# A change to a kernel

A Trainium2 kernel in raw Bass. Each change is traced through the code before it is run; then its result is given, and at the end why.

## The inputs

From the reference program:

~~~python
kernel_name = 'mk_prb_d1_jaxref_r4_c3cc49'
_drawn_inputs = setup_inputs
def setup_inputs(seed: int=0):
    np.random.seed(seed)
    _w = jnp.asarray
    def _L0_attn_setup():
        import jax, jax.numpy as jnp
        import numpy as np
        N_HEAD = 16
        N_EMBED = 512
        N_BLOCK = 512
        THETA = 10000.0
        def _rope_cos_sin(n_head, head_dim):
            freqs = THETA ** (-(jnp.arange(0, head_dim, 2, dtype=jnp.float32) / head_dim))
            t = jnp.arange(n_head, dtype=jnp.float32)
            ang = jnp.outer(t, freqs)
            return (jnp.cos(ang)[None, :, None, :], jnp.sin(ang)[None, :, None, :])
        def _apply_rope(x, cos, sin):
            B, H, T, hd = x.shape
            xp = x.reshape(B, H, T, hd // 2, 2)
            a, b = (xp[..., 0], xp[..., 1])
            out = jnp.stack([a * cos - b * sin, a * sin + b * cos], axis=-1)
            return out.reshape(B, H, T, hd)
        key = jax.random.key(seed)
        ks = jax.random.split(key, 5)
        E = N_EMBED
        x = jax.random.normal(ks[0], (2, 512, E), dtype=jnp.float32)
        s = 1.0 / np.sqrt(E)
        w_attn = jax.random.normal(ks[1], (E, 3 * E), dtype=jnp.float32) * s
        b_attn = jnp.zeros((3 * E,), dtype=jnp.float32)
        w_proj = jax.random.normal(ks[2], (E, E), dtype=jnp.float32) * s
        b_proj = jnp.zeros((E,), dtype=jnp.float32)
        return {'x': x, 'w_attn': w_attn, 'b_attn': b_attn, 'w_proj': w_proj, 'b_proj': b_proj}
    _L0_attn_in = _L0_attn_setup()
    def _L0_ffn_setup():
        import jax, jax.numpy as jnp
        import numpy as np
        TOP_K = 2
        key = jax.random.key(seed)
        k1, k2, k3, k4 = jax.random.split(key, 4)
        B, S, H, I, E = (2, 256, 512, 352, 8)
        hidden_states = jax.random.normal(k1, (B, S, H), dtype=jnp.float32)
        gate_w = jax.random.normal(k2, (E, H), dtype=jnp.float32) * (1.0 / np.sqrt(H))
        w1 = jax.random.normal(k3, (E, 2 * I, H), dtype=jnp.float32) * (1.0 / np.sqrt(H))
        w2 = jax.random.normal(k4, (E, H, I), dtype=jnp.float32) * (1.0 / np.sqrt(I))
        return {'hidden_states': hidden_states, 'gate_w': gate_w, 'w1': w1, 'w2': w2}
    _L0_ffn_in = _L0_ffn_setup()
    _d = {'L0_attn_x': _L0_attn_in['x'], 'L0_attn_w_attn': _L0_attn_in['w_attn'], 'L0_attn_b_attn': _L0_attn_in['b_attn'], 'L0_attn_w_proj': _L0_attn_in['w_proj'], 'L0_attn_b_proj': _L0_attn_in['b_proj'], 'L0_ffn_gate_w': _L0_ffn_in['gate_w'], 'L0_ffn_w1': _L0_ffn_in['w1'], 'L0_ffn_w2': _L0_ffn_in['w2']}
    _x0 = _d['L0_attn_x']
    _d['L0_attn_x'] = jax.random.normal(jax.random.fold_in(jax.random.key(seed), 1), (2, 1024, 512), dtype=_x0.dtype)
    del _x0
    return _d
def setup_inputs(seed=0):
    import zlib
    import numpy as np
    out = dict(_drawn_inputs(seed))
    spreads = {'L0_attn_b_attn': (0.0, 0.8), 'L0_attn_b_proj': (0.0, 0.1)}
    factors = {}
    for name, (base, spread) in spreads.items():
        noise = np.random.default_rng([zlib.crc32(name.encode()), seed]).standard_normal(out[name].shape)
        drawn = base * np.exp(spread * noise) if base else spread * noise
        out[name] = jnp.asarray(drawn.astype(out[name].dtype))
    for name, factor in factors.items():
        out[name] = (out[name] * factor).astype(out[name].dtype)
    return out
~~~

## The kernel

This version passes the check below. Parts that the changes do not touch are left out, as marked.

~~~python
import concourse.bass as bass
from concourse import mybir
from contextlib import ExitStack
F32 = mybir.dt.float32
F32R = mybir.dt.float32r
BF16 = mybir.dt.bfloat16
U32 = mybir.dt.uint32
I32 = mybir.dt.int32
ALU = mybir.AluOpType
ACT = mybir.ActivationFunctionType
AX = mybir.AxisListType
P = 128
B, S, D = 2, 1024, 512
T = B * S
H, HD = 16, 32
DK = D // P
CH = 512
NCH = T // CH
TPC = CH // P
NT = T // P
E, I, TOPK = 8, 352, 2
HG = P // HD
NG = H // HG
QK_TILES = 2 * NG
EPS = 1e-5
SCALE = float(D) ** -0.5
NEG = -3.0e38
SLOT_TILES = T * TOPK // P + E - 1
CLEARS = 5
CLEAR_TILES = -(-SLOT_TILES // (NCH * CLEARS)) * NCH * CLEARS
I_TILES = [(0, 128), (128, 128), (256, 96)]
def as_f32(ap):
    return ap.bitcast(F32)
class Memory:
    def __init__(self, nc, ctx):
        self.nc, self.ctx = nc, ctx
    def sbuf(self, name, shape, dtype):
        return self.ctx.enter_context(self.nc.sbuf_tensor(name, shape, dtype))
    def psum(self, name, shape, dtype=F32):
        return self.ctx.enter_context(self.nc.psum_tensor(name, shape, dtype))
    def sem(self, name):
        return self.ctx.enter_context(self.nc.semaphore(name))
def project_qkv(nc, keep, scratch, x, w_attn, bias_qk, bias_qk_pair, bias_v, gate_t, rope_cos, rope_sin,
                rope_cos_col, rope_sin_col):
    ctx = ExitStack()
    with ctx:
# ... lines 47 to 70 left out
        STG = 4
# ... lines 72 to 92 left out
        CHOICE_LINKS = 11
        RING = 6
        banks = [m.psum(f"bank{i}", [P, CH]) for i in range(RING)]
        USES = DK + 1 + TPC + QK_TILES + 1
        U_GATE, U_V, U_LT, U_QK = DK, DK + 1, DK + 1 + TPC, DK + 2 + TPC
# ... lines 98 to 137 left out
        def _(sp):
            sp.sem_inc(st_ready, QK_TILES)
            for s in st_free:
                sp.sem_inc(s, 32)
            for s in v_free:
                sp.sem_inc(s, 16)
            def load_x(c):
                sp.dma_start(x_raw[:, c * TPC:(c + 1) * TPC, :], x_view[c]).then_inc(x_in[c], 16)
            def load_w(i):
                lo, hi = parts[i]
                sp.dma_start(w_raw[:, :, lo:hi], w_view[:, :, lo:hi]).then_inc(w_in[i], 16)
            load_x(0)
            load_w(1)
            load_w(0)
            sp.wait_ge(x_in[0], 16)
            load_x(1)
            load_w(2)
            for c in range(2, NCH):
                load_x(c)
            with sp.Fori(0, NCH) as c:
                sp.wait_ge(xn_done, (c + 1) * TPC)
                sp.dma_start(x_raw[:, bass.ds(c * TPC, TPC), :], xn[:]).then_inc(xn_stored, 16)
                for a in range(TPC):
                    sp.wait_ge(v_ready, c * TPC + (a + 1))
                    sp.dma_start(v_view[:, bass.ds(c * TPC + a, 1), :], st_v[:, a:a + 1, :]).then_inc(v_free[a], 16)
                for i in range(QK_TILES):
                    sp.wait_ge(st_ready, c * QK_TILES + (i + 1 + QK_TILES))
                    sp.dma_start(qk_hi_view[i, :, bass.ds(c * CH, CH)], as_f32(st_hi[:, i % STG, :])).then_inc(st_free[i % STG], 16)
                    sp.dma_start(qk_lo_view[i, :, bass.ds(c * CH, CH)], as_f32(st_lo[:, i % STG, :])).then_inc(st_free[i % STG], 16)
            for s in st_free:
                sp.wait_ge(s, 32 + 32 * NCH * QK_TILES // STG)
            for s in v_free:
                sp.wait_ge(s, 16 + 16 * NCH)
            sp.wait_ge(cleared, 16 * NCH * CLEARS)
            sp.wait_ge(xn_stored, 16 * NCH)
        @block.gpsimd
        def _(pool):
            nc.gpsimd.iota(iota_e[:], pattern=[[1, E]], base=0, channel_multiplier=0,
                           allow_small_or_imprecise_dtypes=True).then_inc(iota_done, 1)
            pool.wait_ge(iota_done, 1)
            nc.gpsimd.memset(ident[:], 0.0).then_inc(pool_chain, 1)
            pool.wait_ge(pool_chain, 1)
            nc.gpsimd.affine_select(out=ident[:], in_=ident[:], compare_op=ALU.not_equal, fill=1.0, base=0,
                                    pattern=[[-1, P]], channel_multiplier=1).then_inc(ident_done, 1)
            pool.wait_ge(rope_in, 32)
            sign = sin_row[:].rearrange("p (n two) -> p n two", two=2)
            for i, (lo, hi) in enumerate(parts[1:]):
                w = w_raw[:, :, lo:hi]
                pair = w.rearrange("p k (n two) -> p k n two", two=2)
                t = turned[i].rearrange("p k (n two) -> p k n two", two=2)
                pool.wait_ge(w_in[1 + i], 16)
                for k in range(DK):
                    for j in range(2):
                        last = nc.gpsimd.tensor_tensor(t[:, k, :, j], pair[:, k, :, 1 - j], sign[:, :, j], ALU.mult)
                last.then_inc(pool_chain, 1)
                pool.wait_ge(pool_chain, 2 + i)
                for k in range(DK):
                    last = nc.gpsimd.tensor_tensor(w[:, k, :], w[:, k, :], cos_row[:], ALU.mult)
                last.then_inc(turn_done, 1)
            for c in range(1, NCH):
                pool.wait_ge(rstd_done, 2)
                pool.wait_ge(bank_full, (c - 1) * USES + DK)
                pool.wait_ge(xn_stored, c * 16)
                for a in range(TPC):
                    t = c * TPC + a
                    nc.gpsimd.tensor_scalar(xn[:, a, :], x_raw[:, t, :], mean_var[:, t, 0:1], rstd[:, t:t + 1],
                                            ALU.subtract, ALU.mult).then_inc(xn_done, 1)
        @block.scalar
        def _(act):
            act.dma_start(cos_row[:], rope_cos.partition_broadcast(P)).then_inc(rope_in, 16)
            act.dma_start(sin_row[:], rope_sin.partition_broadcast(P)).then_inc(rope_in, 16)
            act.dma_start(gate_raw[:], gate_t.rearrange("(k p) e -> p k e", p=P)).then_inc(gate_in, 16)
            act.dma_start(bias_v_row[:], bias_v.partition_broadcast(P)).then_inc(small_in, 16)
            act.dma_start(small[:, 0, :], bias_qk).then_inc(small_in, 16)
            act.dma_start(small[:, 1, :], bias_qk_pair).then_inc(small_in, 16)
            act.dma_start(small[:, 2, :], rope_cos_col).then_inc(small_in, 16)
            act.dma_start(small[:, 3, :], rope_sin_col).then_inc(small_in, 16)
            act.wait_ge(stats_done, 1)
            act.wait_ge(eps_done, 1)
            nc.scalar.activation(root[:, 0:TPC], mean_var[:, 0:TPC, 1], ACT.Sqrt, bias=eps[:]).then_inc(root_done, 1)
            act.wait_ge(shift_done, 1)
            for a in range(TPC):
                nc.scalar.activation(xn[:, a, :], x_raw[:, a, :], ACT.Identity, bias=shift[:, a:a + 1],
                                     scale=rstd[:, a:a + 1]).then_inc(xn_done, 1)
            act.wait_ge(gate_in, 16)
            nc.scalar.copy(gate_hi[:], gate_raw[:]).then_inc(whi_done, 1)
            act.wait_ge(zeros_done, 1)
            def qk_high(i):
                lo, hi = parts[1 + i]
                act.wait_ge(sum_done, i + 1)
                nc.scalar.copy(w_hi[:, :, lo:hi], w_raw[:, :, lo:hi]).then_inc(wqk_hi_done, 1)
            def chunk(c):
                first = isinstance(c, int)
                for k in range(DK):
                    act.wait_ge(bank_full, c * USES + (k + 1))
                    nc.scalar.copy(xt_hi[:, k, :], banks[k % RING][:]).then_inc(hi_done, 1)
                if first:
                    act.wait_ge(w_in[0], 16)
                    nc.scalar.copy(w_hi[:, :, 2 * D:3 * D], w_raw[:, :, 2 * D:3 * D]).then_inc(whi_done, 1)
                    qk_high(0)
                    act.wait_ge(stats_done, NCH)
                    nc.scalar.activation(root[:, TPC:NT], mean_var[:, TPC:NT, 1], ACT.Sqrt, bias=eps[:]).then_inc(root_done, 1)
                for i in range(QK_TILES):
                    u = U_QK + i
                    act.wait_ge(bank_full, c * USES + (u + 1))
                    act.wait_ge(st_free[i % STG], c * (QK_TILES // STG * 32) + (i // STG + 1) * 32)
                    nc.scalar.activation(st_hi[:, i % STG, :], banks[u % RING][:], ACT.Identity,
                                         bias=bias_rot[:, i:i + 1]).then_inc(hi_done, 1)
                    if i < CLEARS:
                        act.dma_start(clear_rows[bass.ds(c * CLEARS + i, 1)].rearrange("o p j d -> (o p) j d"),
                                      zeros[:].unsqueeze(1).to_broadcast([P, CLEAR_TILES // (NCH * CLEARS), D])).then_inc(cleared, 16)
                    if first and i == 0:
                        qk_high(1)
                    if i == 4:
                        act.wait_ge(shift_ready, c + 1)
                        nc.scalar.activation(expd[:], shifted[:], ACT.Exp).then_inc(expd_done, 1)
            chunk(0)
            with act.Fori(1, NCH) as c:
                chunk(c)
        @block.vector
        def _(dve):
            n = [0]
            def link(ins):
                n[0] += 1
                ins.then_inc(chain, 1)
                dve.wait_ge(chain, n[0])
# ... lines 264 to 283 left out
            def qk_sum(i):
                w = w_raw[:, :, parts[1 + i][0]:parts[1 + i][1]]
                dve.wait_ge(turn_done, i + 1)
                nc.vector.tensor_tensor(w, w, turned[i], ALU.add).then_inc(sum_done, 1)
            def qk_low(i):
                lo, hi = parts[1 + i]
                dve.wait_ge(wqk_hi_done, i + 1)
                nc.vector.tensor_tensor(w_lo[:, :, lo:hi], w_raw[:, :, lo:hi], as_f32(w_hi[:, :, lo:hi]), ALU.subtract).then_inc(wqk_done, 1)
            statistics(0)
            invert(0, TPC, 1)
            nc.vector.scalar_tensor_tensor(shift[:], mean_var[:, 0:TPC, 0], -1.0, rstd[:, 0:TPC],
                                           ALU.mult, ALU.mult).then_inc(shift_done, 1)
            dve.wait_ge(whi_done, 1)
            nc.vector.tensor_tensor(gate_lo[:], gate_raw[:], as_f32(gate_hi[:]), ALU.subtract).then_inc(wlo_done, 1)
            def link_in_chunk(c, number, ins):
                ins.then_inc(choice, 1)
                dve.wait_ge(choice, c * CHOICE_LINKS + (number + 1))
            def per_token(ap):
                return ap.unsqueeze(2).to_broadcast([P, TPC, E])
            def shift_logits(c):
                dve.wait_ge(bank_free, c * (DK + 2) + (DK + 2))
                link_in_chunk(c, 0, nc.vector.tensor_reduce(top1[:], logits[:], AX.X, ALU.max))
                nc.vector.tensor_tensor(shifted[:], logits[:], per_token(top1[:]), ALU.subtract).then_inc(shift_ready, 1)
            def choose(c):
                V = nc.vector
# ... lines 309 to 327 left out
                V.tensor_tensor(keep["both"][:, tiles, :], mask[:, 0], mask[:, 1], ALU.add)
# ... lines 329 to 337 left out
            def chunk(c):
                first = isinstance(c, int)
                HI = DK + QK_TILES
                for k in range(DK):
                    dve.wait_ge(hi_done, c * HI + (k + 1))
                    nc.vector.tensor_tensor(xt_lo[:, k, :], banks[k % RING][:], as_f32(xt_hi[:, k, :]),
                                            ALU.subtract).then_inc(bank_free, 1)
                if first:
                    dve.wait_ge(whi_done, 2)
                    nc.vector.tensor_tensor(w_lo[:, :, 2 * D:3 * D], w_raw[:, :, 2 * D:3 * D], as_f32(w_hi[:, :, 2 * D:3 * D]),
                                            ALU.subtract).then_inc(wlo_done, 1)
                u = U_GATE
# ... lines 350 to 374 left out
                for i in range(QK_TILES):
                    u = U_QK + i
                    dve.wait_ge(hi_done, c * HI + (DK + i + 1))
                    nc.vector.scalar_tensor_tensor(st_lo[:, i % STG, :], banks[u % RING][:], bias_rot[:, i:i + 1],
                                                   as_f32(st_hi[:, i % STG, :]), ALU.add, ALU.subtract).then_inc(st_ready, 1)
                    if first and i == 1:
                        qk_low(1)
# ... lines 382 to 393 left out
            def claim(c, u):
                if u >= RING:
                    sem, per, number = reads[u - RING]
                    pe.wait_ge(sem, c * per + (number + (QK_TILES if sem is st_ready else 0)))
                else:
                    pe.wait_ge(st_ready, c * QK_TILES + (QK_TILES - RING + u + 1))
# ... lines 400 to 440 left out
def route(nc, m, keep, count_banks):
# ... lines 442 to 444 left out
    before = m.sbuf("before", [P, P], BF16)
    ones = m.sbuf("ones16", [P, P], BF16)
    mask, both = keep["mask"], keep["both"]
# ... lines 448 to 451 left out
    base = m.sbuf("base", [P, E], F32)
# ... lines 453 to 456 left out
    owner = m.sbuf("owner", [1, 2, SLOT_TILES], F32)
    consts, pool_chain = m.sem("consts_r"), m.sem("pool_chain_r")
    chain, counted = m.sem("chain_r"), m.sem("counted")
    route_done = m.sem("route_done")
    def pool_part(pool):
        nc.gpsimd.iota(iota_rows[:], pattern=[[P, NT]], base=0, channel_multiplier=0,
                       allow_small_or_imprecise_dtypes=True).then_inc(consts, 1)
        nc.gpsimd.iota(iota_tile[:], pattern=[[1, SLOT_TILES]], base=0, channel_multiplier=0,
                       allow_small_or_imprecise_dtypes=True).then_inc(consts, 1)
        pool.wait_ge(consts, 2)
        nc.gpsimd.memset(ones[:], 1.0).then_inc(consts, 1)
        nc.gpsimd.memset(before[:], 0.0).then_inc(pool_chain, 1)
        pool.wait_ge(pool_chain, 1)
        nc.gpsimd.affine_select(out=before[:], in_=before[:], compare_op=ALU.is_ge, fill=1.0, base=0,
                                pattern=[[-1, P]], channel_multiplier=1).then_inc(consts, 1)
    def pe_part(pe):
        pe.wait_ge(consts, 4)
        rows = both[:].rearrange("p a e -> p (a e)")
        nc.tensor.matmul(rank_ps[:, 0:NT * E], before[:], rows, start=True, stop=True).then_inc(counted, 1)
        nc.tensor.matmul(total_ps[:, 0:NT * E], ones[:], rows, start=True, stop=True).then_inc(counted, 1)
    def dve_part(dve):
        n = [0]
        def link(ins):
            n[0] += 1
            ins.then_inc(chain, 1)
            dve.wait_ge(chain, n[0])
        V = nc.vector
        for b in prefix:
            link(V.memset(b[:, 0:NT // 2, :], 0.0))
        dve.wait_ge(consts, 4)
        dve.wait_ge(counted, 2)
        link(V.tensor_copy(prefix[0][:, NT // 2:, :], total_ps[:, 0:NT * E].rearrange("p (a e) -> p a e", e=E)))
        at, step = 0, 1
# ... lines 490 to 516 left out
def experts(nc, keep, scratch, x, b_proj, w1_t, w2_t):
    ctx = ExitStack()
    with ctx:
# ... lines 520 to 526 left out
        RES = 4
# ... lines 528 to 552 left out
        def run_tiles(engine, tile, start=0):
# ... lines 554 to 559 left out
        def past(i, least):
            return not isinstance(i, int) or i >= least
        def early(i):
            return isinstance(i, int) and i < 2
        @block.sync
        def _(sp):
            def tile(i, r, half):
                if not early(i):
                    sp.wait_ge(turned, i - 1)
                sp.dma_start(rows[:, r:r + 1, :], in_rows[bass.ds(i, 1)].rearrange("a p d -> p a d")).then_inc(rows_in[r], 16)
            tile(0, 0, 0)
            tile(1, 1, 0)
            for a in range(NT):
                if a >= RES:
                    sp.wait_ge(res_done, a - RES + 1)
                sp.dma_start(res[:, a % RES, :], x_rows[a]).then_inc(res_in[a % RES], 16)
            run_tiles(sp, tile, 2)
        @block.gpsimd
        def _(pool):
            nc.gpsimd.memset(ident[:], 0.0).then_inc(pool_chain, 1)
            pool.wait_ge(pool_chain, 1)
            nc.gpsimd.affine_select(out=ident[:], in_=ident[:], compare_op=ALU.not_equal, fill=1.0, base=0,
                                    pattern=[[-1, P]], channel_multiplier=1).then_inc(ident_done, 1)
            pool.wait_ge(bp_in, 16)
            for a in range(NT):
                pool.wait_ge(res_in[a % RES], 16 * (a // RES + 1))
                nc.gpsimd.tensor_tensor(res[:, a % RES, :], res[:, a % RES, :], bp[:], ALU.add).then_inc(biased, 1)
            for e in range(E):
                pool.wait_ge(weights_in[e], 3 * 16)
                pool.sem_inc(expert_ready, 1)
            def tile(i, r, half):
                pool.wait_ge(y_read, i + 1)
                pool.dma_start(y_rows[bass.ds(i, 1)].rearrange("a p d -> p a d"), y[:, r:r + 1, :]).then_inc(y_out[r], 16)
            run_tiles(pool, tile)
            pool.wait_ge(y_out[0], 16 * ((SLOT_TILES + 1) // 2))
            pool.wait_ge(y_out[1], 16 * (SLOT_TILES // 2))
        @block.scalar
        def _(act):
            act.dma_start(bp[:], b_proj.partition_broadcast(P)).then_inc(bp_in, 16)
            for e in range(E):
                if e:
                    act.wait_ge(res_done, min(3 * e, NT))
                act.dma_start(w1[:, e], w1_t[e].rearrange("(k p) n -> p k n", p=P)).then_inc(weights_in[e], 16)
                act.dma_start(w2[:, e, 0:2, :], w2_t[e, 0:2 * P, :].rearrange("(k p) n -> p k n", p=P)).then_inc(weights_in[e], 16)
                act.dma_start(w2[0:I - 2 * P, e, 2, :], w2_t[e, 2 * P:I, :]).then_inc(weights_in[e], 16)
            def rows_to_sbuf(i, r):
                act.wait_ge(turned, i + 1)
                if not early(i):
                    act.wait_ge(gu_full, 2 * (i - 1))
                nc.scalar.copy(rows_t[r][:], turn_ps[:]).then_inc(turned_read, 1)
            def y_to_sbuf(i, r, half):
                act.wait_ge(y_full, i + 1)
                if not early(i):
                    act.wait_ge(y_out[r], half * 16)
                nc.scalar.copy(y[:, r, :], down[r][:]).then_inc(y_read, 1)
            def tile(i, r, half):
                if past(i, 2):
                    y_to_sbuf(i - 2, r, half - 1)
                act.wait_ge(gu_full, i * 2 + 1)
                if past(i, 1):
                    act.wait_ge(hidden_done, i)
                nc.scalar.activation(gated[:], gu[r][0][:, 0:I], ACT.Silu).then_inc(silu_done, 1)
                if not (isinstance(i, int) and i == SLOT_TILES - 1):
                    rows_to_sbuf(i + 1, 1 - r)
            rows_to_sbuf(0, 0)
            run_tiles(act, tile)
            y_to_sbuf(SLOT_TILES - 2, 1, (SLOT_TILES - 2) // 2)
            y_to_sbuf(SLOT_TILES - 1, 0, (SLOT_TILES - 1) // 2)
        @block.vector
        def _(dve):
            for a in range(NT):
                dve.wait_ge(proj_full, a + 1)
                dve.wait_ge(biased, a + 1)
                nc.vector.tensor_tensor(o_t[:, :, a * P:(a + 1) * P], gu[a % 2][0][:].rearrange("p (g t) -> p g t", t=P),
                                        res[:, a % RES, :].rearrange("p (g t) -> p g t", t=P), ALU.add).then_inc(res_done, 1)
            def hidden_to_sbuf(i, r):
                dve.wait_ge(hid_turned, i + 1)
                if not early(i):
                    dve.wait_ge(y_full, i - 1)
                nc.vector.tensor_copy(hidden_t[r][:, 0:2, :], hid_ps[:, 0:2 * P].rearrange("p (k t) -> p k t", t=P))
                nc.vector.tensor_copy(hidden_t[r][0:I - 2 * P, 2, :], hid_ps[0:I - 2 * P, 2 * P:3 * P]).then_inc(hid_read, 1)
            def tile(i, r, half):
                if not (isinstance(i, int) and i == 0):
                    hidden_to_sbuf(i - 1, 1 - r)
                dve.wait_ge(silu_done, i + 1)
                dve.wait_ge(gu_full, i * 2 + 2)
                if not early(i):
                    dve.wait_ge(hid_turned, i - 1)
                nc.vector.tensor_tensor(hidden[r][:], gu[r][1][:, 0:I], gated[:], ALU.mult).then_inc(hidden_done, 1)
            run_tiles(dve, tile)
            hidden_to_sbuf(SLOT_TILES - 1, 0)
# ... lines 651 to 668 left out
            def up(i, r, e, j):
                for k in range(DK):
                    last = nc.tensor.matmul(gu[r][j][:, 0:I], rows_t[r][:, k * P:(k + 1) * P],
                                            w1[:, bass.ds(e, 1), k, j * I:(j + 1) * I].rearrange("p o n -> p (o n)"),
                                            start=(k == 0), stop=(k == DK - 1))
                last.then_inc(gu_full, 1)
            def turn_hidden(i, r):
                pe.wait_ge(hidden_done, i + 1)
                if not (isinstance(i, int) and i == 0):
                    pe.wait_ge(hid_read, i)
                for k, (at, n) in enumerate(I_TILES):
                    last = nc.tensor.transpose(hid_ps[0:n, k * P:(k + 1) * P], hidden[r][:, at:at + n], ident[:])
                last.then_inc(hid_turned, 1)
            def down_product(i, r, e):
                pe.wait_ge(hid_read, i + 1)
                if not early(i):
                    pe.wait_ge(y_read, i - 1)
                for k, (at, n) in enumerate(I_TILES):
                    last = nc.tensor.matmul(down[r][:], hidden_t[r][0:n, k, :],
                                            w2[0:n, bass.ds(e, 1), k, :].rearrange("p o n -> p (o n)"),
                                            start=(k == 0), stop=(k == len(I_TILES) - 1))
                last.then_inc(y_full, 1)
            def expert_of(i):
                return pe.value_load(tile_expert[0:1, bass.ds(i, 1)], min_val=0, max_val=E - 1)
            def tile(i, r, half):
                if past(i, 2):
                    before = expert_of(i - 2)
                e = expert_of(i)
                if past(i, 2):
                    down_product(i - 2, r, before)
                pe.wait_ge(turned_read, i + 1)
                if past(i, 2):
                    pe.wait_ge(hidden_done, i - 1)
                pe.wait_ge(expert_ready, e + 1)
                up(i, r, e, 0)
                if past(i, 1):
                    turn_hidden(i - 1, 1 - r)
                if not (isinstance(i, int) and i == SLOT_TILES - 1):
                    turn_rows(i + 1, 1 - r, half if r == 0 else half + 1)
                up(i, r, e, 1)
            turn_rows(0, 0, 0)
            run_tiles(pe, tile)
            down_product(SLOT_TILES - 2, 1, expert_of(SLOT_TILES - 2))
            turn_hidden(SLOT_TILES - 1, 0)
            down_product(SLOT_TILES - 1, 0, expert_of(SLOT_TILES - 1))
def combine(nc, keep, scratch, out):
    RINGS = 8
    ctx = ExitStack()
    with ctx:
        m = Memory(nc, ctx)
        first = m.sbuf("first", [P, RINGS, D], F32)
        second = m.sbuf("second", [P, RINGS, D], F32)
        weight, slot, total = keep["weight"], keep["slot"], keep["o_t"]
        got = [[m.sem(f"got{j}{r}") for r in range(RINGS)] for j in range(TOPK)]
        one_added, both_added, stored = m.sem("one_added"), m.sem("both_added"), m.sem("stored")
        out_rows = out.rearrange("b (a p) (g t) -> (b a) p g t", p=P, t=P)
        block = ctx.enter_context(nc.Block())
        @block.gpsimd
        def _(pool):
            for a in range(NT):
                r = a % RINGS
                if a >= RINGS:
                    pool.wait_ge(both_added, a - RINGS + 1)
                for j, row in enumerate((first, second)):
                    pool.indirect_dma_start(out=row[:, r, :], out_offset=None, in_=scratch["y"],
                                            in_offset=bass.IndirectOffsetOnAxis(ap=slot[:, j, a:a + 1], axis=0)).then_inc(got[j][r], 16)
        @block.sync
        def _(sp):
            for a in range(NT):
                sp.wait_ge(both_added, a + 1)
                sp.dma_start(out_rows[a], total[:, :, a * P:(a + 1) * P]).then_inc(stored, 16)
            sp.wait_ge(stored, 16 * NT)
        @block.vector
        def _(dve):
            for a in range(NT):
                r, nth = a % RINGS, 16 * (a // RINGS + 1)
                rows = total[:, :, a * P:(a + 1) * P]
                dve.wait_ge(got[0][r], nth)
                nc.vector.scalar_tensor_tensor(rows, first[:, r, :].rearrange("p (g t) -> p g t", t=P), weight[:, 0, a:a + 1], rows,
                                               ALU.mult, ALU.add).then_inc(one_added, 1)
                dve.wait_ge(got[1][r], nth)
                dve.wait_ge(one_added, a + 1)
                nc.vector.scalar_tensor_tensor(rows, second[:, r, :].rearrange("p (g t) -> p g t", t=P), weight[:, 1, a:a + 1], rows,
                                               ALU.mult, ALU.add).then_inc(both_added, 1)
def attend(nc, keep, scratch, w_proj):
    PAIR = 2
    PAIRS = HG // PAIR
    SETS = B * PAIRS
    ROUNDS = NG * SETS
    TQ = S // P
    NC = S // CH
    STACK = 3 * HD + 2
    steps = [(c, j) for c in range(NC) for j in range((c + 1) * TPC)]
    NS = len(steps)
    units = [(h, i, c) for h in range(PAIR) for i in range(TQ) for c in range(i // TPC + 1)]
    NU = len(units)
    PER = NU // NS
    LEAD = 2
    RING = 3
    TURN_STEP = 2
    TURN_AT = TURN_STEP * PER
    TURN_BANK = TURN_AT % RING
    def place(u):
        return u + (u >= TURN_AT)
    def bank_at(at):
        return 1 if at == NU else at % RING
    def bank_before(at, turned):
        back, bank = 0, bank_at(at)
        while True:
            at -= 1
            if at < 0:
                back, at = back + 1, NU
            if bank_at(at) == bank and (turned or at != TURN_AT):
                return back, at
    ctx = ExitStack()
    with ctx:
        m = Memory(nc, ctx)
        q_st = [m.sbuf(f"q_stack{i}", [P, PAIR, S], F32R) for i in range(SETS)]
        k_st = [m.sbuf(f"k_stack{i}", [P, PAIR, S], F32R) for i in range(SETS)]
        v_st = [m.sbuf(f"v_ones{i}", [P, TQ, PAIR, 2 * HD], F32) for i in range(SETS)]
        PR = 4
        probs = m.sbuf("probs", [P, PR, PAIR, CH], F32)
        o_raw = m.sbuf("o_raw", [P, NC, CH], F32)
        sums = m.sbuf("sums", [P, NC, CH], F32)
        inv = m.sbuf("inv", [P, NC, CH], F32)
        mx = [m.sbuf(f"mx{i}", [P, PAIR, TQ], F32) for i in range(2)]
        mx_far = m.sbuf("mx_far", [P, PAIR, TQ - TPC], F32)
        row_hi = m.sbuf("row_hi", [PAIR * TQ, P], F32R)
        row_lo = m.sbuf("row_lo", [PAIR * TQ, P], F32R)
        ident = m.sbuf("ident2", [P, P], F32)
        ident16 = m.sbuf("ident16", [P, P], BF16)
        mask_m = m.sbuf("mask_m", [P, P], BF16)
        mask_t = m.sbuf("mask_t", [P, P], BF16)
        carrier = m.sbuf("carrier_p", [P, SETS * NS], F32)
        o_t = keep["o_t"]
        scores_t = [m.psum(f"scores_t{r}", [P, CH]) for r in range(RING)]
        o_acc = [m.psum(f"o_acc{c}", [P, CH]) for c in range(NC)]
        mb = [m.psum(f"maxima{r}", [P, CH]) for r in range(RING)]
        scattered = m.sem("scattered")
        w_proj_in = m.sem("w_proj_in")
        masked = m.sem("probs_masked")
        blank, consts, minus_ones = m.sem("blank"), m.sem("consts"), m.sem("minus_ones")
        loaded = [m.sem(f"stack_in{i}") for i in range(SETS)]
        row_in = m.sem("row_in")
        m_full = m.sem("m_full")
        m_free = m.sem("m_free")
        mx_done, turned = m.sem("mx_done"), m.sem("mx_turned")
        row_hi_done, row_lo_done = m.sem("row_hi_done"), m.sem("row_lo_done")
        st_full = m.sem("st_full")
        exp_done = m.sem("exp_done")
        pv_done = m.sem("pv_done")
        o_read = m.sem("o_read")
        norm_done = m.sem("norm_done")
        inv_done = m.sem("inv_done")
        PIECES = 8
        LOADS = 6 + PAIR
        NORMS = NC * PIECES
        def stack_rows(name):
            return scratch[name].rearrange("(r h d) t -> r d h t", r=2, d=HD)
        v_rows = scratch["v"].rearrange("(a p) (h d) -> h p a d", p=P, d=HD)
        route_pool, route_pe, route_dve, route_done = route(nc, m, keep, scores_t[0:2])
        block = ctx.enter_context(nc.Block())
        def run_rounds(engine, round_):
            round_(0, 0, 0)
            with engine.Fori(0, NG - 1) as g:
                for s in range(1, SETS + 1):
                    round_(g * SETS + s, s % SETS, g + s // SETS)
            for s in range(1, SETS):
                round_((NG - 1) * SETS + s, s, NG - 1)
        def below(n, number):
            return n < number if isinstance(n, int) else number > 1
        PW = CH // PIECES
        NORM_FROM = TPC + 3
        LAG = 1
        NORM_LATE = NS - NORM_FROM
        def norm_number(n, c, q):
            return (n - 1) * (NORMS // PAIRS) + (c * PIECES + q + 1)
        def norm_at(n, i, g, k, norm):
            if isinstance(n, int) and n == ROUNDS - 1:
                for q in range(2 * (k - NORM_FROM), 2 * (k - NORM_FROM) + 2):
                    if 0 <= q < PIECES:
                        norm(n, i, g, 0, q)
            elif i % PAIRS == PAIRS - 1:
                if k >= NORM_FROM:
                    norm(n, i, g, 0, k - NORM_FROM)
            elif not (isinstance(n, int) and n == 0):
                c, q = divmod(k + NORM_LATE, PIECES)
                if c < NC:
                    norm(n - 1, (i - 1) % SETS, g - (i == 0), c, q)
        diagonals = [k for k, (c, j) in enumerate(steps) if j >= c * TPC]
        def diagonal(k):
            return k in diagonals
        @block.sync
        def _(sp):
            for s, n in ((exp_done, RING), (pv_done, PR), (o_read, NC), (norm_done, NORMS)):
                sp.sem_inc(s, n)
            def load(i, g):
                b, pair = i // PAIRS, i % PAIRS
                toks = slice(b * S, (b + 1) * S)
                for part, r, (hi0, hi1, lo) in ((q_st[i], 0, (0, 2, 1)), (k_st[i], 1, (0, 1, 2))):
                    for at, name in ((hi0, "qk_hi"), (lo, "qk_lo"), (hi1, "qk_hi")):
                        sp.dma_start(as_f32(part[at * HD:(at + 1) * HD, :, :]),
                                     stack_rows(name)[r, :, bass.ds(g * HG + pair * PAIR, PAIR), toks]).then_inc(loaded[i], 16)
                for h in range(PAIR):
                    src = v_rows[bass.ds(g * HG + pair * PAIR + h, 1), :, b * TQ:(b + 1) * TQ, :]
                    sp.dma_start(v_st[i][:, :, h, 0:HD], src.rearrange("o p a d -> (o p) a d")).then_inc(loaded[i], 16)
            def rows(n, i):
                sp.wait_ge(row_lo_done, n + 1)
                for at, row in ((3 * HD, row_hi), (3 * HD + 1, row_lo)):
                    sp.dma_start(as_f32(q_st[i][at:at + 1, :, :].rearrange("o h (i t) -> o (h i) t", t=P)),
                                 as_f32(row[:])).then_inc(row_in, 16)
            def round_(n, i, g):
                if below(n, ROUNDS - 3):
                    if not (isinstance(n, int) and n == 0):
                        sp.wait_ge(pv_done, n * NS + PR)
                    load((i + 3) % SETS, g + (i + 3) // SETS)
                if below(n, ROUNDS - 1):
                    rows(n + 1, (i + 1) % SETS)
            for i in range(3):
                load(i, 0)
            rows(0, 0)
            run_rounds(sp, round_)
        @block.gpsimd
        def _(pool):
            for i in range(SETS):
                nc.gpsimd.memset(as_f32(k_st[i][3 * HD:STACK, :, :]), -1.0).then_inc(minus_ones, 1)
            pool.wait_ge(minus_ones, SETS)
            route_pool(pool)
            for t in (ident, ident16, mask_m, mask_t):
                nc.gpsimd.memset(t[:], 0.0).then_inc(blank, 1)
            for i in range(SETS):
                nc.gpsimd.memset(v_st[i][:, :, :, HD:2 * HD], 1.0).then_inc(consts, 1)
            pool.wait_ge(blank, 4)
            for t in (ident, ident16):
                nc.gpsimd.affine_select(out=t[:], in_=t[:], compare_op=ALU.not_equal, fill=1.0, base=0,
                                        pattern=[[-1, P]], channel_multiplier=1).then_inc(consts, 1)
            nc.gpsimd.affine_select(out=mask_m[:], in_=mask_m[:], compare_op=ALU.is_ge, fill=NEG, base=0,
                                    pattern=[[-1, P]], channel_multiplier=1).then_inc(consts, 1)
            nc.gpsimd.affine_select(out=mask_t[:], in_=mask_t[:], compare_op=ALU.is_ge, fill=NEG, base=0,
                                    pattern=[[1, P]], channel_multiplier=-1).then_inc(consts, 1)
            pool.wait_ge(route_done, 1)
            for a in range(NT):
                for j in range(TOPK):
                    pool.indirect_dma_start(out=scratch["routed"], out_offset=bass.IndirectOffsetOnAxis(
                        ap=keep["slot"][:, j, a:a + 1], axis=0), in_=keep["x_rows"][:, a, :], in_offset=None).then_inc(scattered, 16)
            def norm(n, i, g, c, q):
                b, cols = i // PAIRS, slice(q * PW, (q + 1) * PW)
                pool.wait_ge(inv_done, norm_number(n, c, q))
                nc.gpsimd.tensor_tensor(o_t[:, bass.ds(g, 1), b * S + c * CH + q * PW:b * S + c * CH + (q + 1) * PW],
                                        o_raw[:, c:c + 1, cols], inv[:, c:c + 1, cols], ALU.mult).then_inc(norm_done, 1)
            def round_(n, i, g):
                for k in range(NS):
                    if diagonal(k) and not (isinstance(n, int) and n == 0):
                        pool.wait_ge(exp_done, n * (PAIR * NS) + (PAIR * (k + 1) + RING))
                        p = probs[:, k % PR, :, 0:P]
                        at = i * len(diagonals) + diagonals.index(k)
                        nc.gpsimd.tensor_tensor(carrier[:, at:at + 1], ident[:, 0:1], ident[:, 0:1], ALU.mult)
                        nc.gpsimd.affine_select(out=p, in_=p, compare_op=ALU.is_ge, fill=0.0, base=0,
                                                pattern=[[0, PAIR], [1, P]], channel_multiplier=-1).then_inc(masked, 1)
                    if k >= LAG:
                        norm_at(n, i, g, k - LAG, norm)
                    elif not (isinstance(n, int) and n == 0):
                        norm_at(n - 1, (i - 1) % SETS, g - (i == 0), k - LAG + NS, norm)
            run_rounds(pool, round_)
            for k in range(NS - LAG, NS):
                norm_at(ROUNDS - 1, SETS - 1, NG - 1, k, norm)
            for q in range(PIECES):
                norm(ROUNDS - 1, SETS - 1, NG - 1, 1, q)
            pool.wait_ge(scattered, 16 * TOPK * NT)
        @block.scalar
        def _(act):
            act.dma_start(keep["w_proj"][:], w_proj.rearrange("(g p) d -> p g d", p=P)).then_inc(w_proj_in, 16)
            def row_high(n):
                act.wait_ge(turned, n + 1)
                if not (isinstance(n, int) and n == 0):
                    act.wait_ge(row_in, n * 32)
                nc.scalar.copy(row_hi[:], mb[TURN_BANK][0:PAIR * TQ, 0:P]).then_inc(row_hi_done, 1)
            def o_out(n, i, c, h, row):
                at = (i % PAIRS * PAIR + h) * HD
                to = (o_raw, sums)[row][at:at + HD, c, :]
                if h == 0 and row == 0:
                    act.wait_ge(pv_done, n * NS + ((c + 1) * (c + 2) // 2 * TPC + PR))
                    if i % PAIRS == 0:
                        act.wait_ge(norm_done, n * (NORMS // PAIRS) + (c + 1) * PIECES)
                ins = nc.scalar.activation(to, o_acc[c][(2 * h + row) * HD:(2 * h + row + 1) * HD, :], ACT.Copy,
                                           scale=1.0 if row else SCALE)
                if h == 1 and row == 1:
                    ins.then_inc(o_read, 1)
            def round_(n, i, g):
                for k, (c, j) in enumerate(steps):
                    w = min(CH, (c + 1) * CH - j * P)
                    for h in range(PAIR):
                        e = PAIR * k + h
                        act.wait_ge(st_full, n * (PAIR * NS) + (e + 1))
                        if h == 0:
                            act.wait_ge(pv_done, n * NS + (k + 1))
                        nc.scalar.activation(probs[:, k % PR, h, 0:w], scores_t[e % RING][:, 0:w], ACT.Exp).then_inc(exp_done, 1)
                        if k in (1, 2) and not (isinstance(n, int) and n == 0):
                            o_out(n - 1, (i - 1) % SETS, 1, k - 1, h)
                        if k in (TPC + 1, TPC + 2):
                            o_out(n, i, 0, k - TPC - 1, h)
                    if k == TURN_STEP and below(n, ROUNDS - 1):
                        row_high(n + 1)
            row_high(0)
            run_rounds(act, round_)
            for h in range(PAIR):
                for row in range(2):
                    o_out(ROUNDS - 1, SETS - 1, 1, h, row)
            act.wait_ge(w_proj_in, 16)
        @block.vector
        def _(dve):
            def unit(n, i, u):
                h, t, c = units[u]
                w = min(CH, (t + 1) * P - c * CH)
                dve.wait_ge(m_full, n * NU + (u + 1))
                to = mx[i % 2][:, h, t:t + 1] if c == 0 else mx_far[:, h, t - TPC:t - TPC + 1]
                nc.vector.tensor_reduce(to, mb[bank_at(place(u))][:, 0:w], AX.X, ALU.max).then_inc(m_free, 1)
            def join(n, i):
                dve.wait_ge(m_free, n * NU + NU)
                far = mx[i % 2][:, :, TPC:TQ]
                nc.vector.tensor_tensor(far, far, mx_far[:], ALU.max).then_inc(mx_done, 1)
            def row_low(n):
                dve.wait_ge(row_hi_done, n + 1)
                nc.vector.tensor_tensor(row_lo[:], mb[TURN_BANK][0:PAIR * TQ, 0:P], as_f32(row_hi[:]), ALU.subtract).then_inc(row_lo_done, 1)
            def invert(n, i, g, c, q):
                cols = slice(q * PW, (q + 1) * PW)
                dve.wait_ge(o_read, n * NC + (c + 1 + NC))
                dve.wait_ge(norm_done, norm_number(n, c, q))
                nc.vector.reciprocal(inv[:, c, cols], sums[:, c, cols]).then_inc(inv_done, 1)
            def round_(n, i, g):
                for k in range(NS):
                    if k == TURN_STEP + 1 and below(n, ROUNDS - 1):
                        row_low(n + 1)
                    if below(n, ROUNDS - 2):
                        for u in range(k * PER, (k + 1) * PER):
                            unit(n + 2, (i + 2) % SETS, u)
                    norm_at(n, i, g, k, invert)
                if below(n, ROUNDS - 2):
                    join(n + 2, (i + 2) % SETS)
            route_dve(dve)
            for u in range(NU):
                unit(0, 0, u)
            join(0, 0)
            for u in range(NU):
                if u == TURN_AT + 2:
                    row_low(0)
                unit(1, 1, u)
            join(1, 1)
            run_rounds(dve, round_)
            for q in range(PIECES):
                invert(ROUNDS - 1, SETS - 1, NG - 1, 1, q)
        @block.tensor
        def _(pe):
            def claim(n, at):
                back, before = bank_before(at, not (isinstance(n, int) and n == 0))
                if isinstance(n, int) and n < back:
                    return
                if before == TURN_AT:
                    pe.wait_ge(row_lo_done, n - back)
                else:
                    number = before - (before > TURN_AT) + 1
                    pe.wait_ge(m_free, min(n * NU - back * NU + number, ROUNDS * NU) if isinstance(n, int) else n * NU + (number - back * NU))
            def unit(n, i, u):
                h, t, c = units[u]
                w = min(CH, (t + 1) * P - c * CH)
                diag = t // TPC == c
                claim(n, place(u))
                out = mb[bank_at(place(u))]
                last = nc.tensor.matmul(out[:, 0:w], q_st[i][0:3 * HD, h, t * P:(t + 1) * P],
                                        k_st[i][0:3 * HD, h, c * CH:c * CH + w], start=True, stop=not diag)
                if diag:
                    last = nc.tensor.matmul(out[:, w - P:w], ident16[:], mask_m[:], start=False, stop=True)
                last.then_inc(m_full, 1)
            def turn(n, i, frame):
                pe.wait_ge(mx_done, n + 1)
                claim(frame, TURN_AT)
                nc.tensor.transpose(mb[TURN_BANK][0:PAIR * TQ, 0:P], mx[i % 2][:].rearrange("p h i -> p (h i)"), ident[:]).then_inc(turned, 1)
            def scores(n, i, k, h):
                c, j = steps[k]
                t0 = max(c * CH, j * P)
                w = (c + 1) * CH - t0
                diag = diagonal(k) and isinstance(n, int) and n == 0
                e = PAIR * k + h
                pe.wait_ge(exp_done, n * (PAIR * NS) + (e + 1))
                out = scores_t[e % RING]
                last = nc.tensor.matmul(out[:, 0:w], k_st[i][0:STACK, h, j * P:(j + 1) * P],
                                        q_st[i][0:STACK, h, t0:t0 + w], start=True, stop=not diag)
                if diag:
                    last = nc.tensor.matmul(out[:, 0:P], ident16[:], mask_t[:], start=False, stop=True)
                last.then_inc(st_full, 1)
            def values(n, i, k):
                c, j = steps[k]
                w = min(CH, (c + 1) * CH - j * P)
                if j == 0:
                    pe.wait_ge(o_read, n * NC + (c + 1))
                if diagonal(k) and not (isinstance(n, int) and n == 0):
                    pe.wait_ge(masked, n * len(diagonals) + (diagonals.index(k) + 1 - len(diagonals)))
                else:
                    pe.wait_ge(exp_done, n * (PAIR * NS) + (PAIR * (k + 1) + RING))
                for h in range(PAIR):
                    last = nc.tensor.matmul(o_acc[c][2 * HD * h:2 * HD * (h + 1), CH - w:CH], v_st[i][:, j, h, :],
                                            probs[:, k % PR, h, 0:w], start=(j == 0), stop=(j == (c + 1) * TPC - 1))
                last.then_inc(pv_done, 1)
            def round_(n, i, g):
                if below(n, ROUNDS - 2):
                    pe.wait_ge(loaded[(i + 2) % SETS], (g + ((i + 2) // SETS + 1)) * 16 * LOADS)
                for k in range(NS):
                    if k == TURN_STEP and below(n, ROUNDS - 1):
                        turn(n + 1, (i + 1) % SETS, n + 2)
                    for h in range(PAIR):
                        if k + LEAD < NS:
                            scores(n, i, k + LEAD, h)
                        elif below(n, ROUNDS - 1):
                            if h == 0 and k + LEAD == NS:
                                pe.wait_ge(row_in, n * 32 + 64)
                            scores(n + 1, (i + 1) % SETS, k + LEAD - NS, h)
                        if below(n, ROUNDS - 2):
                            unit(n + 2, (i + 2) % SETS, k * PER + h)
                    values(n, i, k)
            route_pe(pe)
            pe.wait_ge(consts, SETS + 4)
            pe.wait_ge(minus_ones, SETS)
            pe.wait_ge(loaded[0], 16 * LOADS)
            for u in range(NU):
                unit(0, 0, u)
            pe.wait_ge(loaded[1], 16 * LOADS)
            for u in range(NU):
                if u == TURN_AT:
                    turn(0, 0, 1)
                unit(1, 1, u)
            pe.wait_ge(row_in, 32)
            pe.wait_ge(route_done, 1)
            for k in range(LEAD):
                for h in range(PAIR):
                    scores(0, 0, k, h)
            nc.disable_value_cache = True
            run_rounds(pe, round_)
            nc.disable_value_cache = False
def attention_and_experts(nc, x, w_attn, bias_qk, bias_qk_pair, bias_v, w_proj, b_proj, gate_t, w1_t, w2_t,
                          rope_cos, rope_sin, rope_cos_col, rope_sin_col, out):
    scratch = {
        "qk_hi": nc.dram_tensor("qk_hi", [2 * D, T], F32).ap(),
        "qk_lo": nc.dram_tensor("qk_lo", [2 * D, T], F32).ap(),
        "v": nc.dram_tensor("v_all", [T, D], F32).ap(),
        "routed": nc.dram_tensor("routed", [CLEAR_TILES * P, D], F32).ap(),
        "y": nc.dram_tensor("y_all", [SLOT_TILES * P, D], F32).ap(),
    }
    ctx = ExitStack()
    with ctx:
        m = Memory(nc, ctx)
        keep = {
            "o_t": m.sbuf("o_t", [P, NG, T], F32),
            "w_proj": m.sbuf("w_proj", [P, NG, D], F32),
            "slot": m.sbuf("slot", [P, TOPK, NT], U32),
            "weight": m.sbuf("weight", [P, TOPK, NT], F32),
            "tile_expert": m.sbuf("tile_expert", [1, SLOT_TILES], I32),
        }
        with ExitStack() as until_attended:
            m = Memory(nc, until_attended)
            keep["x_rows"] = m.sbuf("x_rows", [P, NT, D], F32)
            keep["mask"] = m.sbuf("mask", [P, TOPK, NT, E], F32)
            keep["both"] = m.sbuf("both", [P, NT, E], BF16)
            project_qkv(nc, keep, scratch, x, w_attn, bias_qk, bias_qk_pair, bias_v, gate_t, rope_cos, rope_sin,
                        rope_cos_col, rope_sin_col)
            attend(nc, keep, scratch, w_proj)
        experts(nc, keep, scratch, x, b_proj, w1_t, w2_t)
        combine(nc, keep, scratch, out)
def kernel(L0_attn_x, L0_attn_w_attn, L0_attn_b_attn, L0_attn_w_proj, L0_attn_b_proj, L0_ffn_gate_w, L0_ffn_w1, L0_ffn_w2):
    import numpy as np
    import concourse.bacc as bacc
    from concourse.bass_utils import run_bass_kernel_spmd
    half = HD // 2
    freqs = np.float32(10000.0) ** (-(np.arange(0, HD, 2, dtype=np.float32) / np.float32(HD)))
    angle = np.outer(np.arange(H, dtype=np.float32), freqs).astype(np.float32)
    cos = np.repeat(np.cos(angle).reshape(-1), 2).astype(np.float32)
    sin = (np.repeat(np.sin(angle).reshape(-1), 2) * np.tile([-1.0, 1.0], H * half)).astype(np.float32)
    def columns(v):
        return v.reshape(QK_TILES, P).T
    b = np.asarray(L0_attn_b_attn)
    b_qk = b[:2 * D]
    pair = b_qk.reshape(-1, 2)[:, ::-1].reshape(-1)
    laid_out = {
        "x": L0_attn_x, "w_attn": L0_attn_w_attn, "bias_qk": columns(b_qk), "bias_qk_pair": columns(pair),
        "bias_v": b[2 * D:], "w_proj": L0_attn_w_proj, "b_proj": L0_attn_b_proj,
        "gate_t": np.asarray(L0_ffn_gate_w).T, "w1_t": np.asarray(L0_ffn_w1).transpose(0, 2, 1),
        "w2_t": np.asarray(L0_ffn_w2).transpose(0, 2, 1), "rope_cos": cos, "rope_sin": sin,
        "rope_cos_col": columns(np.tile(cos, 2)), "rope_sin_col": columns(np.tile(sin, 2)),
    }
    nc = bacc.Bacc("TRN2", target_bir_lowering=False, num_devices=1)
    arrays, args = {}, []
    for name, value in laid_out.items():
        a = np.ascontiguousarray(value)
        arrays[f"in_{name}"] = a
        args.append(nc.dram_tensor(f"in_{name}", a.shape, mybir.dt.from_np(a.dtype), kind="ExternalInput").ap())
    args.append(nc.dram_tensor("out_0", (B, S, D), F32, kind="ExternalOutput").ap())
    attention_and_experts(nc, *args)
    r = run_bass_kernel_spmd(nc, [arrays], core_ids=[0])
    return r.results[0]["out_0"]
~~~

## The check

Each version is built for the chip and then run in the instruction-level simulator with its race detector on. The run must end, and the outputs must be finite and agree with the reference within bounds. A version can fail by a data race, a semaphore race, a deadlock, NaN or inf, wrong values, a read of memory that it has not written, or a refusal by the build. The simulator fills memory that was never written with NaN and refuses most reads of bytes that still belong to an earlier tile. The race detector takes semaphore waits and drains, with what follows from them, as order. Queue order serves between TensorE's matmuls and transposes, except in the row-tile case below; on another engine it does not order a compute instruction's write after an earlier compute instruction's read, whatever the distance. It also counts as data races, when nothing orders them, two engines on one PSUM bank and 32-partition quadrant, reads included; two matmuls from different row tiles of one tiling mode into one bank and quadrant; and two Pool instructions in which different Q7 cores both read or both write the same 16 partitions, the cores being counted from each operand's start partition. A wait on an engine's compute instruction covers its earlier compute instructions. Most reads of SBUF or PSUM bytes last written under another tensor's name are refused, padding included.

## Change 1, to the kernel above

~~~diff
--- before.py
+++ after.py
@@ -806,7 +806,7 @@
         mb = [m.psum(f"maxima{r}", [P, CH]) for r in range(RING)]
         scattered = m.sem("scattered")
         w_proj_in = m.sem("w_proj_in")
-        masked = m.sem("probs_masked")
+        masked, v_ones = m.sem("probs_masked"), m.sem("v_ones")
         blank, consts, minus_ones = m.sem("blank"), m.sem("consts"), m.sem("minus_ones")
         loaded = [m.sem(f"stack_in{i}") for i in range(SETS)]
         row_in = m.sem("row_in")
@@ -890,14 +890,9 @@
             run_rounds(sp, round_)
         @block.gpsimd
         def _(pool):
-            for i in range(SETS):
-                nc.gpsimd.memset(as_f32(k_st[i][3 * HD:STACK, :, :]), -1.0).then_inc(minus_ones, 1)
-            pool.wait_ge(minus_ones, SETS)
             route_pool(pool)
             for t in (ident, ident16, mask_m, mask_t):
                 nc.gpsimd.memset(t[:], 0.0).then_inc(blank, 1)
-            for i in range(SETS):
-                nc.gpsimd.memset(v_st[i][:, :, :, HD:2 * HD], 1.0).then_inc(consts, 1)
             pool.wait_ge(blank, 4)
             for t in (ident, ident16):
                 nc.gpsimd.affine_select(out=t[:], in_=t[:], compare_op=ALU.not_equal, fill=1.0, base=0,
@@ -906,6 +901,12 @@
                                     pattern=[[-1, P]], channel_multiplier=1).then_inc(consts, 1)
             nc.gpsimd.affine_select(out=mask_t[:], in_=mask_t[:], compare_op=ALU.is_ge, fill=NEG, base=0,
                                     pattern=[[1, P]], channel_multiplier=-1).then_inc(consts, 1)
+            pool.wait_ge(consts, 4)
+            for i in range(SETS):
+                nc.gpsimd.memset(as_f32(k_st[i][3 * HD:STACK, :, :]), -1.0).then_inc(minus_ones, 1)
+            pool.wait_ge(minus_ones, SETS)
+            for i in range(SETS):
+                nc.gpsimd.memset(v_st[i][:, :, :, HD:2 * HD], 1.0).then_inc(v_ones, 1)
             pool.wait_ge(route_done, 1)
             for a in range(NT):
                 for j in range(TOPK):
@@ -1086,8 +1087,7 @@
                             unit(n + 2, (i + 2) % SETS, k * PER + h)
                     values(n, i, k)
             route_pe(pe)
-            pe.wait_ge(consts, SETS + 4)
-            pe.wait_ge(minus_ones, SETS)
+            pe.wait_ge(consts, 4)
             pe.wait_ge(loaded[0], 16 * LOADS)
             for u in range(NU):
                 unit(0, 0, u)
@@ -1097,6 +1097,8 @@
                     turn(0, 0, 1)
                 unit(1, 1, u)
             pe.wait_ge(row_in, 32)
+            pe.wait_ge(minus_ones, SETS)
+            pe.wait_ge(v_ones, SETS)
             pe.wait_ge(route_done, 1)
             for k in range(LEAD):
                 for h in range(PAIR):
~~~

### Trace

1. The diff, hunk by hunk.
 - Semaphores: a new one, `v_ones`, beside `masked`.
 - Pool start: the four `k_st[i][3 * HD:STACK]` memsets with `pool.wait_ge(minus_ones, SETS)`, and the four `v_st[..., HD:2 * HD]` memsets, leave their places.
 - Pool later: after the `affine_select` block come `pool.wait_ge(consts, 4)`, the k_st memsets, the `minus_ones` wait, and the v_st memsets incrementing `v_ones`.
 - PE start: `consts` is awaited at 4 instead of SETS + 4 = 8; the `minus_ones` wait leaves.
 - PE before the first scores: waits on `minus_ones` and `v_ones`, both at SETS = B * PAIRS = 2 * 2 = 4.

2. Semaphore name and supply. The tensors are called `v_ones0` to `v_ones3`, and the Python list is `v_st`, so neither is shadowed. One more semaphore among about thirty in this scope stays within the 256 on the core, of which some are reserved. Closed.

3. Count of `consts`. Increments now: ident 1, ident16 2, mask_m 3, mask_t 4. The v_st memsets no longer add to it. Both waiters ask for 4, the whole total, so no other mix of increments can meet it. `route` uses a separate semaphore, "consts_r", also reaching 4: two iotas, `ones`, `before`. `v_ones` gets 1 to 4 and is asked for 4; `minus_ones` likewise on Pool and PE.

4. Does an early PE unit read the moved rows? `unit` reads `q_st[i][0:3 * HD, ...]` and `k_st[i][0:3 * HD, ...]`, partitions 0 to 95. The k_st memset covers 96 and 97. First trip u=0 is h=0, t=0, c=0: w=128, a diagonal, so `ident16` and `mask_m` are also read, covered by consts 4. The last, u=NU-1, still stops at partition 95. `turn(0, 0, 1)` reads `ident`, also under consts 4. Units need neither removed wait.

5. First reader of partitions 96 and 97: `scores`, with `k_st[i][0:STACK, ...]`, STACK = 98. The earliest call is `scores(0, 0, 0, 0)`, after `pe.wait_ge(minus_ones, SETS)`. Waiting for 4 covers all sets, so round 1 on set 1, and round 15 on set 3, are covered too. The q_st rows 96 and 97 come by `rows`, with the unchanged `row_in` waits.

6. First reader of the ones: `values(0, 0, 0)` takes `v_st[i][:, j, h, :]`, 64 columns, inside `run_rounds`. It follows `pe.wait_ge(v_ones, SETS)` on PE. Columns 0 to 31 come from `load`, under `loaded`. Can that DMA clash with a later memset? The DMA writes `0:HD`, the memset `HD:2 * HD`; disjoint bytes. `load` writes k_st partitions 0 to 95 only, so those memsets are disjoint too, including set 3's load in round 0.

7. Pool cores. A k_st memset starts at partition 96, so counted from its start, core 0 writes partitions 96 and 97, while a full-height instruction gives them to core 6. Is such a pair unordered? Before it stand the four `affine_select`s on 128 partitions; `pool.wait_ge(consts, 4)` waits for all four, and that also covers the earlier blank memsets and route's instructions. Trips i=0 to 3 among themselves use the same core. After it, the v_st memsets start at partition 0, but `pool.wait_ge(minus_ones, SETS)` stands between. The check wants order between two Pool instructions in which different Q7 cores both write the same 16 partitions; both sides have a wait.

8. What the removed early wait had ordered. It separated core 0's rows from `route_pool`'s first iotas. Those memsets are gone from there, so route's iotas have only the prior block's Pool work before them, all native-core `tensor_scalar`s in its last printed loop. Inside `route_pool`, the `consts` and `pool_chain` waits are untouched.
 `ident` and the rest still have `blank` at 4 between memset and select. The removed v_st memsets carried no wait.

9. Progress. Before the memsets Pool waits only on its own `consts_r`, `pool_chain`, `blank` and `consts`, all from earlier Pool instructions. `route_done` comes after the memsets. PE runs `route_pe`, both unit batches and the row turn; its new waits need only Pool. DVE's `route_dve` needs `consts_r` and `counted`, neither behind a moved line. The rest of `route` and `dve_part` is partly left out, but takes no `minus_ones` or `v_ones` semaphore. No cycle forms.

10. Legality: the memsets are the same instructions on SBUF operands; only place and semaphore change. No allocation changes in size.

11. Weighing. No fault was found. The riskiest new access is the core-0 memset of partitions 96 and 97 amid full-height Pool work, closed by `pool.wait_ge(consts, 4)` before and the `minus_ones` wait after; PE's first read is closed by its moved waits. The version is expected to pass.

Verdict before the run: it passes the check (chance of passing: 95 in 100).

### Result

The version passed the check.

## Why change 1 passed

A near version failed with a data race:

~~~text
RaceCondition: Serialization hazard (Pool instruction with Q7 core 6 writing SBUF partitions 96-111 then Pool instruction with Q7 core 0 writing SBUF partitions 96-111): the earlier instruction is Pool instruction #57 and engine Pool is only synchronized with Pool instructions through #53 when the current instruction issues; two Q7 cores both reading, or both writing, the same 16 SBUF partitions at the same time can corrupt data and hang the Pool engine (seen on trn2 hardware). Make the Pool engine wait for the earlier instruction's completion before it issues the current one.
Earlier instruction:
[cut]
~~~

From that version to this one:

~~~diff
--- before.py
+++ after.py
@@ -902,4 +902,5 @@
             nc.gpsimd.affine_select(out=mask_t[:], in_=mask_t[:], compare_op=ALU.is_ge, fill=NEG, base=0,
                                     pattern=[[1, P]], channel_multiplier=-1).then_inc(consts, 1)
+            pool.wait_ge(consts, 4)
             for i in range(SETS):
                 nc.gpsimd.memset(as_f32(k_st[i][3 * HD:STACK, :, :]), -1.0).then_inc(minus_ones, 1)
~~~

The place most easily broken is the boundary before the moved memsets of `k_st[i][3 * HD:STACK, :, :]`. They start at partition 96 and cover two rows, so their core 0 writes partitions 96 and 97. The preceding `affine_select` calls start at partition 0, so there core 6 writes partitions 96-111. The line `pool.wait_ge(consts, 4)` makes Pool wait for all four selects before the first memset issues.

The near version lacks only that line. Its message names the pair of cores, 6 then 0, on partitions 96-111, with Pool synchronized through #53 while the earlier instruction is #57. The numbers #54 to #57 are four, which fits the four selects after `pool.wait_ge(blank, 4)`; that #57 is the `mask_t` select is likely, as the message's listing is cut.

The rule is the message's: two Q7 cores must not both write the same 16 partitions unordered, cores being counted from the operand's start. On the far side, `pool.wait_ge(minus_ones, SETS)` separates the memsets from the full-height `v_st` ones.

In the kernel before the change the memsets stood first, with that same `minus_ones` wait after them. PE's moved wait on `minus_ones` and its new wait on `v_ones`, both at SETS, precede the first `scores` and `values`.

On a chip. No chip run of this version is shown, and a pass in the simulator leaves that open.

The trace in hindsight. The forecast was right. Step 7 decided it: it found core 0 against core 6 on the rows at 96 and named `pool.wait_ge(consts, 4)` before and `minus_ones` after. The near run confirms the first of these; removing the second was not run. Steps 4 to 6 rightly tie each read to its wait. Step 8 rested on the prior block's Pool work as printed, and step 9 on `route` and `dve_part`, which are partly left out; the pass settles both doubts for the simulator only.

To carry over. When a Pool instruction on an operand starting at a nonzero partition is moved, check that a Pool wait or an explicit drain separates it from its new neighbours on both sides where different cores, counted from each operand's own start, write the same 16 partitions.
